# A change to a kernel

A Trainium2 kernel in raw Bass for eight cores. Each change is traced through the code before it is run; then its result is given, and at the end why.

## The inputs

From the reference program:

~~~python
kernel_name = 'mk_xattn_ffn_d1_seqx_r4_00b82a'
~~~

The reference program's inputs, by name, type and shape, before any split over the cores:

~~~text
x: float32 [8, 100, 512]
ctx_2048: float32 [8, 361, 512]
L0_xattn_Wq: float32 [512, 512]
L0_xattn_Wk: float32 [512, 512]
L0_xattn_Wv: float32 [512, 512]
L0_ffn_gate_w: float32 [16, 512]
L0_ffn_w_gate: float32 [16, 352, 512]
L0_ffn_w_up: float32 [16, 352, 512]
L0_ffn_w_down: float32 [16, 512, 352]
~~~

## The kernel

This version passes the check below. Parts that the changes do not touch are left out, as marked.

~~~python
import math
from contextlib import ExitStack
import concourse.bass as bass
from concourse import mybir
F32 = mybir.dt.float32
F32R = mybir.dt.float32r
F16 = mybir.dt.float16
I32 = mybir.dt.int32
ALU = mybir.AluOpType
ACT = mybir.ActivationFunctionType
AX = mybir.AxisListType
CORES = 8
P = 128
CHUNK = 512
# ... lines 15 to 17 left out
CONTEXT = 361
GUESS_SCALE = -0.5 * math.log(2.0) / 2 ** 23
GUESS_BIAS = 0.5 * math.log(2.0) * (127 - 0.043)
def xattn_moe_program(nc, head, ck_in, w_qv, w_moe, out):
    N, D = out.shape
    _, KT, CW = ck_in.shape
    M = CONTEXT
    E = (head.shape[1] - D - P) // KT
    UNITS = w_moe.shape[0]
    CHUNKS = UNITS // 3
    FE = CHUNKS * CHUNK // E
    FT = CHUNK // P
    H = 32
    HD = D // H
    HV = HD + 1
    MT = [(r, min(P, M - r)) for r in range(0, M, P)]
# ... lines 34 to 60 stand in the diff
    order.append((CHUNKS - 1, 2))
    unit_at = {unit: u for u, unit in enumerate(order)}
    with ExitStack() as ctx:
        def sem(name):
            return ctx.enter_context(nc.semaphore(name))
        def tensors(stack):
            return (lambda name, shape, dt=F32: stack.enter_context(nc.sbuf_tensor(name, shape, dt)),
                    lambda name, shape, dt=F32: stack.enter_context(nc.psum_tensor(name, shape, dt)))
        sb, _ = tensors(ctx)
        head_sb = sb("head_sb", [P, D + P + KT * E])
        x_in_sb, id32 = head_sb[0:N, 0:D], head_sb[:, D:D + P]
        gate_w = head_sb[:, D + P:].rearrange("p (k e) -> p k e", k=KT)
        id16 = sb("id16", [P, P], F16)
        x1 = sb("x1", [N, D])
# ... lines 75 to 104 stand in the diff
        q_stack = sb("q_stack", [N, H, 4, HD], F16)
        k_stack = [sb(f"k_stack{i}", [P, H, 4, HD], F16) for i in range(2)]
        kn = [sb(f"kn{i}", [P, D]) for i in range(3)]
        xt = sb("xt", [P, KT, N])
        stats_x, mv_x, rstd_xb = sb("stats_x", [N, 6]), sb("mv_x", [N, 2]), sb("rstd_xb", [N, 2])
        sq = [sb(f"sq{i}", [P, H, HV]) for i in range(2)]
        ms, guess, rinv = [sb(name, [P, len(ITEMS), H]) for name in ("ms", "guess", "rinv")]
        nt = [sb(f"nt{i}", [P, len(ITEMS), H]) for i in range(3)]
        proj_bytes = nc.sbuf_base - proj_base
        proj.close()
        sb, _ = tensors(ctx)
        parts += [[sb(f"w_hi{i}", [P, KT, CHUNK], F32R), sb(f"w_lo{i}", [P, KT, CHUNK], F32R)] for i in (4, 5)]
        att = ExitStack()
# ... lines 118 to 135 stand in the diff
        a_parts = [[sb(f"a_hi{i}", [P, FT, N], F32R), sb(f"a_lo{i}", [P, FT, N], F32R)] for i in range(2)]
        silu_g = [sb(f"silu_g{i}", [N, CHUNK]) for i in range(2)]
        act = [sb(f"act{i}", [N, CHUNK]) for i in range(2)]
        tail = ExitStack()
        _, ps = tensors(tail)
        ps("later_g_bank", [P, 2, 512])
        ht_bank = ps("ht_bank", [P, 2, 512])
        tail.close()
        _, ps = tensors(ctx)
        g_bank = ps("g_bank", [P, 2, 512])
        u_bank = ps("u_bank", [P, 2, 512])
        y_bank = ps("y_bank", [P, 512])
        lg_bank = ps("lg_bank", [P, 512])
        at_bank = ps("at_bank", [P, 2, 512])
        head_in = sem("head_in")
        ck_landed, wq_in, wv_in = [sem(f"ck_landed{k}") for k in range(KT)], [sem(f"wq_in{i}") for i in range(2)], [sem(f"wv_in{i}") for i in range(2)]
        raw_in = [sem(f"raw_in{i}") for i in range(RAW_ALL)]
        consts, id16_made, table_loaded = sem("consts"), sem("id16_made"), sem("table_loaded")
# ... lines 154 to 167 stand in the diff
        lg_done, lg_made, negm_made, pexp_made = sem("lg_done"), sem("lg_made"), sem("negm_made"), sem("pexp_made")
        gate_step, rest_made, cw_made = sem("gate_step"), sem("rest_made"), sem("cw_made")
        hi_made, hi_made_dve, lo_made = sem("hi_made"), sem("hi_made_dve"), sem("lo_made")
        g_done, u_done, d_done = sem("g_done"), sem("u_done"), sem("d_done")
        silu_made, act_made = sem("silu_made"), sem("act_made")
        at_done, a_hi_made, a_lo_made = sem("at_done"), sem("a_hi_made"), sem("a_lo_made")
        y_done, y_made, out_written = sem("y_done"), sem("y_made"), sem("out_written")
        block = ctx.enter_context(nc.Block())
        def wait(eng, semaphore, value):
            if value > 0:
                eng.wait_ge(semaphore, value)
        def carry_wait():
            nc.vector.memset(carrier[:, :], 0.0)
        def raw_index(u):
            if u < FIRST_LATER:
                return u % RAW
            n = (u - FIRST_LATER) % RAW_ALL
            return RAW + n if n < RAW_LATER else (FIRST_LATER + n - RAW_LATER) % RAW
        def raw_before(u):
            return max((n for n in range(u) if raw_index(n) == raw_index(u)), default=None)
        def wait_raw(eng, u):
            eng.wait_ge(raw_in[raw_index(u)], 16 * sum(raw_index(n) == raw_index(u) for n in range(u + 1)))
        def part(u, which):
            return parts[SLOT_ORDER[u % SLOTS]][which]
        def slot_free(eng, u):
# ... lines 193 to 203 stand in the diff
            pairs = slice(8 * r, 8 * r + 8)
            if ITEMS[p][0] == "k":
                r0 = MT[ITEMS[p][1]][0]
# ... lines 207 to 222 stand in the diff
            return (lg_bank[0:N, 0:D // 2], g_bank[0:N, CHUNKS % 2, 0:D // 2])[i]
        def segments(j):
            cuts = sorted({0, CHUNK} | {e * FE - j * CHUNK for e in range(E) if 0 < e * FE - j * CHUNK < CHUNK})
            return [(a, b, (j * CHUNK + a) // FE) for a, b in zip(cuts, cuts[1:])]
        @block.sync
        def _(sp):
            sp.dma_start(head_sb[:, :], head).then_inc(head_in, 16)
            for i in range(2):
                ks = slice(i * KT // 2, (i + 1) * KT // 2)
                sp.dma_start(w_q[:, ks, :], w_qv[0][:, ks, :]).then_inc(wq_in[i], 16)
            for k in range(KT):
                sp.dma_start(ck[:, k, :], ck_in[:, k, :]).then_inc(ck_landed[k], 16)
            for i in range(2):
                ks = slice(i * KT // 2, (i + 1) * KT // 2)
                sp.dma_start(w_v[:, ks, :], w_qv[1][:, ks, :]).then_inc(wv_in[i], 16)
            for u, (j, which) in enumerate(order):
                i, before = raw_index(u), raw_before(u)
                if before is not None:
                    sp.wait_ge(lo_made, before + 1)
                elif i >= RAW:
                    sp.wait_ge(scores_done, STEPS)
                elif i == RAW_V:
                    sp.wait_ge(wv_lo_made, 2)
# ... lines 246 to 252 stand in the diff
                sp.wait_ge(y_made, i + 1)
                sp.dma_start(out[:, cols], x1[:, cols]).then_inc(out_written, 16)
            sp.wait_ge(out_written, 2 * 16)
        @block.gpsimd
        def _(pool):
            nc.gpsimd.memset(minus_half[:, :], -0.5).then_inc(consts, 1)
            nc.gpsimd.memset(guess_bias[:, :], GUESS_BIAS).then_inc(consts, 1)
            nc.gpsimd.memset(ms[:, :, :], 1.0).then_inc(consts, 1)
            for i in range(2):
                nc.gpsimd.memset(sq[i][:, :, HD:HV], RMS_EPS).then_inc(consts, 1)
            pool.wait_ge(consts, 2)
            def layer_scale(rstd_b, var_made, scale_made):
# ... lines 265 to 278 stand in the diff
            nc.scalar.activation(neg_m[:, :], guess_bias[0:N, :], ACT.Exp).then_inc(table_loaded, 1)
            sc.wait_ge(table_loaded, 1)
            def split_hi(u):
                wait_raw(sc, u)
                slot_free(sc, u)
                nc.scalar.activation(part(u, 0)[:, :, :], raw[raw_index(u)][:, :, :], ACT.Copy).then_inc(hi_made, 1)
            def squares(p):
                rows = ROWS[p]
                sc.wait_ge(kq_done, p + 1)
                wait(sc, sums_made, p - 1)
                if p == 0:
                    sc.wait_ge(consts, CONSTS_SQ)
                nc.scalar.activation(sq[p % 2][0:rows, :, 0:HD], projected(p).rearrange("p (h d) -> p h d", d=HD),
                                     ACT.Square, scale=float(HD) ** -0.5).then_inc(sq_made, 1)
            def rsqrt_guess(b):
                items = slice(BATCHES[b].start, BATCHES[b].stop)
# ... lines 295 to 309 stand in the diff
                    last = nc.scalar.activation(dst, src, ACT.Copy)
                last.then_inc(evacuated[r], 1)
            def copy_v(t):
                rows = MT[t][1]
                sc.wait_ge(v_done, t + 1)
# ... lines 315 to 365 stand in the diff
                ks = slice(i * KT // 2, (i + 1) * KT // 2)
                nc.scalar.activation(h_parts[0][:, ks, :].rearrange("p k t -> p (k t)"), ht_bank[:, i, 0:KT // 2 * N],
                                     ACT.Copy).then_inc(h_hi_made, 1)
            for i in range(2):
                ks = slice(i * KT // 2, (i + 1) * KT // 2)
                sc.wait_ge(h_lo_made, i + 1)
                nc.scalar.activation(ht[:, ks, :].rearrange("p k t -> p (k t)"), ht_bank[:, i, 0:KT // 2 * N], ACT.Copy).then_inc(ht_made, 1)
            split_hi(4)
            sc.wait_ge(negm_made, 1)
            nc.scalar.activation(pexp[:, :], lg[:, :], ACT.Exp, bias=neg_m[:, :], accum_out=pinv[:, 0:1]).then_inc(pexp_made, 1)
            def act_hi(j):
                sc.wait_ge(at_done, j + 1)
                if j >= 2:
                    sc.wait_ge(d_done, j - 1)
                nc.scalar.activation(a_parts[j % 2][0][:, :, :].rearrange("p k t -> p (k t)"), at_bank[:, j % 2, 0:FT * N],
                                     ACT.Copy).then_inc(a_hi_made, 1)
            sc.wait_ge(rstd_h, 1)
# ... lines 383 to 395 left out
        def _(dve):
# ... lines 397 to 404 left out
            def sums(p):
                rows = ROWS[p]
                dve.wait_ge(sq_made, p + 1)
                if p == 0:
                    dve.wait_ge(consts, CONSTS_SQ)
                nc.vector.tensor_reduce(ms[0:rows, p, :], sq[p % 2][0:rows, :, :], AX.X, ALU.add).then_inc(sums_made, 1)
            def newton_steps(b):
# ... lines 412 to 414 left out
                wait(dve, rinv_made, b)
                nc.vector.tensor_tensor(nt[0][:, items, :], v, y, ALU.mult).then_inc(newton, 1)
                dve.wait_ge(newton, done + 1)
                nc.vector.scalar_tensor_tensor(nt[1][:, items, :], nt[0][:, items, :], -0.5, y, ALU.mult, ALU.mult).then_inc(newton, 1)
                dve.wait_ge(newton, done + 2)
                nc.vector.scalar_tensor_tensor(nt[2][:, items, :], nt[1][:, items, :], 1.5, y, ALU.add, ALU.mult).then_inc(newton, 1)
                dve.wait_ge(newton, done + 3)
                y = nt[2][:, items, :]
                nc.vector.tensor_tensor(nt[0][:, items, :], v, y, ALU.mult).then_inc(newton, 1)
                dve.wait_ge(newton, done + 4)
                nc.vector.scalar_tensor_tensor(nt[1][:, items, :], nt[0][:, items, :], -0.5, y, ALU.mult, ALU.mult).then_inc(newton, 1)
                dve.wait_ge(newton, done + 5)
                nc.vector.scalar_tensor_tensor(rinv[:, items, :], nt[1][:, items, :], 1.5, y, ALU.add, ALU.mult).then_inc(rinv_made, 1)
            def normed(p):
                rows = ROWS[p]
                wait(dve, p_lo_made, p - 2)
                dve.wait_ge(rinv_made, [p in items for items in BATCHES].index(True) + 1)
# ... lines 432 to 472 stand in the diff
                nc.vector.tensor_tensor(wv_parts[1][:, ks, :], w_v[:, ks, :], wv_parts[0][:, ks, :].bitcast(F32),
                                        ALU.subtract).then_inc(wv_lo_made, 1)
            nc.vector.memset(warm[:, :], 0.0).then_inc(warm_made, 1)
            nc.vector.memset(carrier[:, :], 0.0)
            dve.wait_ge(head_in, 16)
            nc.vector.bn_stats(stats_x[:, :], x_in_sb).then_inc(bn_x, 1)
            dve.wait_ge(bn_x, 1)
            carry_wait()
            nc.vector.bn_aggr(mv_x[:, :], stats_x[:, :]).then_inc(bn_x, 1)
            dve.wait_ge(bn_x, 2)
            nc.vector.tensor_scalar(rstd_xb[:, 0:1], mv_x[:, 1:2], LN_EPS, None, ALU.add).then_inc(var_x, 1)
            dve.wait_ge(rstd_x, 1)
# ... lines 485 to 525 stand in the diff
            nc.vector.tensor_scalar(rstd_hb[:, 0:1], mv_h[:, 1:2], LN_EPS, None, ALU.add).then_inc(var_h, 1)
            for i in range(2):
                dve.wait_ge(h_hi_made, i + 1)
                ks = slice(i * KT // 2, (i + 1) * KT // 2)
                nc.vector.tensor_tensor(h_parts[1][:, ks, :].rearrange("p k t -> p (k t)"), ht_bank[:, i, 0:KT // 2 * N],
                                        h_parts[0][:, ks, :].bitcast(F32).rearrange("p k t -> p (k t)"), ALU.subtract).then_inc(h_lo_made, 1)
            split_lo(3)
            dve.wait_ge(lg_done, 1)
            dve.wait_ge(rstd_h, 1)
            nc.vector.tensor_scalar(lg[:, :], lg_bank[0:N, 0:E], rstd_hb[:, 1:2], None, ALU.mult).then_inc(lg_made, 1)
# ... lines 536 to 539 left out
            nc.vector.tensor_scalar(neg_m[:, :], top_l[:, 0:1], -1.0, None, ALU.mult).then_inc(negm_made, 1)
# ... lines 541 to 543 left out
            dve.wait_ge(consts, CONSTS_TOP)
# ... lines 545 to 558 left out
            def act_lo(j):
                dve.wait_ge(a_hi_made, j + 1)
                a = a_parts[j % 2]
                nc.vector.tensor_tensor(a[1][:, :, :].rearrange("p k t -> p (k t)"), at_bank[:, j % 2, 0:FT * N],
                                        a[0][:, :, :].bitcast(F32).rearrange("p k t -> p (k t)"), ALU.subtract).then_inc(a_lo_made, 1)
            ahead = 4
            for j in range(CHUNKS):
                before = range(ahead, min(ahead + 1, UNITS))
                after = range(before.stop, min(before.stop + (2 if j > 0 else 1), UNITS))
# ... lines 568 to 574 left out
                wait(dve, at_done, j - 1)
                for a, b, e in segments(j):
                    last = nc.vector.scalar_tensor_tensor(act[j % 2][:, a:b], u_bank[0:N, j % 2, a:b], cw[:, e:e + 1],
                                                          silu_g[j % 2][:, a:b], ALU.mult, ALU.mult)
                last.then_inc(act_made, 1)
                for u in after:
                    split_lo(u)
# ... lines 582 to 588 stand in the diff
                nc.vector.tensor_tensor(x1[:, cols], x1[:, cols], last_y(i), ALU.add).then_inc(y_made, 1)
        @block.tensor
        def _(pe):
            def project_q():
                pe.wait_ge(xt_made, 1)
                for k in range(KT):
# ... lines 595 to 615 stand in the diff
            def stack_transposes(p):
                rows = ROWS[p]
                if ITEMS[p][0] == "q":
                    pe.wait_ge(p_lo_made, p + 1)
                else:
                    pe.wait_ge(k_doubled, ITEMS[p][1] + 1)
                for r in range(2):
                    wait(pe, evacuated[r], p)
                    for a in range(8):
                        h = 2 * (8 * r + a)
                        pair = stack(p)[0:rows, h:h + 2, :, :].rearrange("p h s d -> p (h s d)")
# ... lines 627 to 693 stand in the diff
                    k = i * KT // 2 + n
                    last = nc.tensor.transpose(ht_bank[:, i, n * N:(n + 1) * N], xhat[:, k * P:(k + 1) * P], id32[0:N, 0:N])
                last.then_inc(ht_done, 1)
            def gate_logits():
                pe.wait_ge(ht_made, 2)
                for k in range(KT):
                    last = nc.tensor.matmul(lg_bank[0:N, 0:E], ht[:, k, :], gate_w[:, k, :], start=(k == 0), stop=(k == KT - 1))
                last.then_inc(lg_done, 1)
            def hidden(j, which, bank, done):
                u = unit_at[(j, which)]
                pe.wait_ge(lo_made, u + 1)
                for i in range(2):
                    ks = range(i * KT // 2, (i + 1) * KT // 2)
                    if (j, which) == (0, 0):
                        pe.wait_ge(h_hi_made, i + 1)
                    for n, (a, b) in enumerate(CASES):
                        if (j, which) == (0, 0) and a == 1:
                            pe.wait_ge(h_lo_made, i + 1)
                        for k in ks:
                            last = nc.tensor.matmul(bank[0:N, j % 2, :], h_parts[a][:, k, :], part(u, b)[:, k, :],
# ... lines 714 to 717 left out
            def act_transposes(j):
                pe.wait_ge(act_made, j + 1)
                wait(pe, a_lo_made, j - 1)
                for f in range(FT):
                    last = nc.tensor.transpose(at_bank[:, j % 2, f * N:(f + 1) * N], act[j % 2][:, f * P:(f + 1) * P], id32[0:N, 0:N])
                last.then_inc(at_done, 1)
            def down(j, fs=range(FT)):
# ... lines 725 to 727 left out
                for f in fs:
                    for n, (a, b) in enumerate(CASES):
                        last = nc.tensor.matmul(y_bank[0:N, :], a_parts[j % 2][a][:, f, :], part(u, b)[:, f, :],
# ... lines 731 to 749 left out
            for i in range(2):
                for f in range(FT):
                    for n, (a, b) in enumerate(CASES):
                        last = nc.tensor.matmul(last_y(i), a_parts[(CHUNKS - 1) % 2][a][:, f, :],
# ... lines 754 to 756 left out
def kernel(x, ctx_2048, L0_xattn_Wq, L0_xattn_Wk, L0_xattn_Wv, L0_ffn_gate_w, L0_ffn_w_gate, L0_ffn_w_up, L0_ffn_w_down):
# ... lines 758 to 760 left out
    B, N, D = x.shape
    M = ctx_2048.shape[1]
    E, F, _ = L0_ffn_w_gate.shape
    KT, CHUNKS = D // P, E * F // CHUNK
# ... lines 765 to 769 left out
    keys = np.broadcast_to(k_major(kv[0::2]), (B, P, KT, D))
    ck = np.concatenate([keys, ctx_t, np.zeros((B, P, KT, -(D + M) % P), np.float32)], axis=3)
    tokens = np.concatenate([np.asarray(x), np.zeros((B, P - N, D), np.float32)], axis=1)
    consts = np.concatenate([np.eye(P, dtype=np.float32), k_major(L0_ffn_gate_w).reshape(P, KT * E)], axis=1)
# ... lines 774 to 788 left out
~~~

## The check

Each version is built for the chip and then run in the instruction-level simulator with its race detector on. The run must end, and the outputs must be finite and agree with the reference within bounds. A version can fail by a data race, a semaphore race, a deadlock, NaN or inf, wrong values, a read of memory that it has not written, or a refusal by the build. The simulator fills memory that was never written with NaN and refuses most reads of bytes that still belong to an earlier tile.

## Change 1, to the kernel above

~~~diff
--- before.py
+++ after.py
@@ -34,27 +34,28 @@
     MTS = len(MT)
     PAIRS = H // 2
     GH = 4
+    QUAD = 32
     HG = H // GH
-    STEP = [(g, t) for t in range(MTS) for g in range(4)]
-    STEP += [(g, t) for g in range(4, HG) for t in range(MTS)]
+    STEP = [((0, 1), 0), ((2, 3), 0), ((4, 5), 0), ((6, 7), 0), ((0, 1), 1), ((2, 3), 1)]
+    STEP += [((0, 1), 2), ((2, 3), 2), ((4, 5), 1), ((4, 5), 2), ((6, 7), 1), ((6, 7), 2)]
     STEPS = len(STEP)
-    LAST_STEP = [STEP.index((g, MTS - 1)) for g in range(HG)]
-    SB, PR = 3, 5
-    OUT_GROUPS = [range(0, 4), range(4, 6), range(6, 7), range(7, HG)]
+    PAIR = 2
+    OUTS = HG // PAIR
+    LAST_STEP = [max(s for s, (gs, _) in enumerate(STEP) if gs[0] == PAIR * b) for b in range(OUTS)]
+    SB, PR, OB = 2, 3, 2
     ITEMS = [("q", 0), ("k", 0), ("k", 1), ("k", 2)]
-    KQ_BANK = [3, 0, 1, 2]
     BATCHES = [range(0, 1), range(1, 2), range(2, 4)]
     ROWS = [N if kind == "q" else MT[t][1] for kind, t in ITEMS]
     CASES = [(0, 0), (0, 1), (1, 0)]
     RAW, RAW_LATER = 7, 2
-    RAW_CK, RAW_Q, RAW_V = 3, 5, 6
+    RAW_Q, RAW_V, RAW_CK = 3, 4, 5
     RAW_ALL = RAW + RAW_LATER
     FIRST_LATER = 10
-    SLOT_ORDER = [3, 4, 5, 0, 1, 2]
+    SLOT_ORDER = [2, 3, 4, 5, 0, 1]
     SLOTS = len(SLOT_ORDER)
-    SLOT_Q, SLOTS_PROJ = 3, (4, 5)
+    SLOTS_SPLIT, SLOTS_PROJ = (0, 1), (4, 5)
     HI_ON_DVE = (0, 1, 2)
-    assert D == KT * P == CHUNK and MTS == 3 and UNITS * CHUNK == 3 * E * FE and FT == KT and 4 * GH * HV <= CHUNK
+    assert D == KT * P == CHUNK and MTS == 3 and UNITS * CHUNK == 3 * E * FE and FT == KT and GH * QUAD == P and HV <= QUAD
     order = []
     for j in range(CHUNKS):
         order += [(j, 0), (j, 1)] + ([(j - 1, 2)] if j else [])
@@ -75,30 +76,29 @@
         xhat = sb("xhat", [N, D])
         ht = sb("ht", [P, KT, N])
         h_parts = [sb("h_hi", [P, KT, N], F32R), sb("h_lo", [P, KT, N], F32R)]
-        stats_h, mv_h, rstd_hb = sb("stats_h", [N, len(OUT_GROUPS), 6]), sb("mv_h", [N, 2]), sb("rstd_hb", [N, 2])
+        stats_h, mv_h, rstd_hb = sb("stats_h", [N, OUTS, 6]), sb("mv_h", [N, 2]), sb("rstd_hb", [N, 2])
         top_l, top_s = sb("top_l", [N, 8]), sb("top_s", [N, 8])
         neg_m, pinv = sb("neg_m", [N, 1]), sb("pinv", [N, 2])
         sc_ext = sb("sc_ext", [N, E + 2])
         minus_half, guess_bias = sb("minus_half", [P, 1]), sb("guess_bias", [P, 1])
         warm = sb("warm", [P, 512], F16)
         carrier = sb("carrier", [1, 1])
-        raw = [sb(f"raw{i}", [P, KT, CHUNK]) for i in range(RAW_CK)]
+        raw = [sb(f"raw{i}", [P, KT, CHUNK]) for i in range(RAW_Q)]
         staging = ExitStack()
         sb, _ = tensors(staging)
+        w_q, w_v = sb("w_q", [P, KT, D]), sb("w_v", [P, KT, D])
         ck = sb("ck", [P, KT, CW])
-        sb("ck_left", [P, 2 * KT * CHUNK - KT * CW])
-        w_q, w_v = sb("w_q", [P, KT, D]), sb("w_v", [P, KT, D])
         staging.close()
         sb, _ = tensors(ctx)
-        raw += [sb(f"raw{i}", [P, KT, CHUNK]) for i in range(RAW_CK, RAW)]
+        raw += [sb(f"raw{i}", [P, KT, CHUNK]) for i in range(RAW_Q, RAW)]
         split = ExitStack()
         sb, _ = tensors(split)
         wv_parts = [sb("wv_hi", [P, KT, D], F32R), sb("wv_lo", [P, KT, D], F32R)]
-        ck_parts = [sb("ck_hi", [P, KT, CW], F32R), sb("ck_lo", [P, KT, CW], F32R)]
+        c_parts = [sb("c_hi", [P, KT, M + M % 2], F32R), sb("c_lo", [P, KT, M + M % 2], F32R)]
         split.close()
         sb, _ = tensors(ctx)
         parts = [[sb(f"w_hi{i}", [P, KT, CHUNK], F32R), sb(f"w_lo{i}", [P, KT, CHUNK], F32R)] for i in range(4)]
-        probs = [sb(f"probs{i}", [P, GH * N]) for i in range(PR)]
+        probs = [sb(f"probs{i}", [P, PAIR, GH * N]) for i in range(PR)]
         lg, pexp, cw, rest = sb("lg", [N, E]), sb("pexp", [N, E]), sb("cw", [N, E]), sb("rest", [N, E + 2])
         proj_base, proj = nc.sbuf_base, ExitStack()
         sb, _ = tensors(proj)
@@ -118,18 +118,19 @@
         sb, ps = tensors(att)
         k_t = sb("k_t", [P, PAIRS, M], F16)
         q_blk = sb("q_blk", [P, PAIRS, 2 * N], F16)
-        v_ext = sb("v_ext", [P, MTS, H * HV])
+        v_ext = sb("v_ext", [P, MTS, H * HV + QUAD - HV])
+        o_t = sb("o_t", [P, HG, N])
         o_inv = sb("o_inv", [N, H])
-        kq_bank = ps("kq_bank", [P, 4, 512])
+        k0_bank, v0_bank = ps("k0_bank", [P, 512]), ps("v0_bank", [P, 512])
+        k1_bank, k2_bank = ps("k1_bank", [P, 512]), ps("k2_bank", [P, 512])
+        q_bank, v1_bank = ps("q_bank", [P, 512]), ps("v1_bank", [P, 512])
         tr_bank = [ps(f"tr_bank{i}", [P, 8 * P], F16) for i in range(2)]
-        v_bank = ps("v_bank", [P, 2, 512])
         att.close()
         banks = ExitStack()
         _, ps = tensors(banks)
-        s_bank = ps("s_bank", [P, SB, 512])
-        o_last = ps("o_last", [P, 512])
-        ps("tr_left", [P, 512])
-        o_bank = ps("o_bank", [P, 3, 512])
+        s_bank = ps("s_bank", [P, SB * PAIR, 512])
+        acc_bank = ps("acc_bank", [P, 2, 512])
+        o_bank = ps("o_bank", [P, OB, 512])
         banks.close()
         sb, ps = tensors(ctx)
         raw += [sb(f"raw{i}", [P, KT, CHUNK]) for i in range(RAW, RAW_ALL)]
@@ -154,14 +155,15 @@
         bn_x, var_x, rstd_x, xn_made = sem("bn_x"), sem("var_x"), sem("rstd_x"), sem("xn_made")
         xt_done, xt_made = sem("xt_done"), sem("xt_made")
         kq_done, v_done = sem("kq_done"), sem("v_done")
-        ck_hi_made, ck_lo_made = sem("ck_hi_made"), sem("ck_lo_made")
+        c_hi_made, c_lo_made = sem("c_hi_made"), sem("c_lo_made")
         wv_hi_made, wv_lo_made = sem("wv_hi_made"), sem("wv_lo_made")
         warm_made, sq_made, sums_made = sem("warm_made"), sem("sq_made"), sem("sums_made")
         guess_made, newton = sem("guess_made"), sem("newton")
-        rinv_made, kn_made, p_hi_made, p_lo_made = sem("rinv_made"), sem("kn_made"), sem("p_hi_made"), sem("p_lo_made")
+        rinv_made, kn_made, q_hi_made, k_hi_made, p_lo_made = sem("rinv_made"), sem("kn_made"), sem("q_hi_made"), sem("k_hi_made"), sem("p_lo_made")
         tr_done, k_doubled = sem("tr_done"), sem("k_doubled")
         evacuated = [sem(f"evacuated{r}") for r in range(2)]
         v_copied, scores_done, probs_made, pv_done = sem("v_copied"), sem("scores_done"), sem("probs_made"), sem("pv_done")
+        acc_copied, o_done = sem("acc_copied"), sem("o_done")
         o_inv_made, o_normed, x1_made = sem("o_inv_made"), sem("o_normed"), sem("x1_made")
         bn_h, var_h, rstd_h, hn_made = sem("bn_h"), sem("var_h"), sem("rstd_h"), sem("hn_made")
         ht_done, ht_made, h_hi_made, h_lo_made = sem("ht_done"), sem("ht_made"), sem("h_hi_made"), sem("h_lo_made")
@@ -193,11 +195,9 @@
             if u >= SLOTS:
                 j, which = order[u - SLOTS]
                 eng.wait_ge((g_done, u_done, d_done)[which], j + 1)
-            elif SLOT_ORDER[u] == SLOT_Q:
-                eng.wait_ge(kq_done, len(ITEMS))
             elif SLOT_ORDER[u] in SLOTS_PROJ:
                 eng.wait_ge(tr_done, 2 * len(ITEMS))
-            else:
+            elif SLOT_ORDER[u] in SLOTS_SPLIT:
                 eng.wait_ge(v_done, MTS)
         def turned(p, r):
             rows, src = ROWS[p], tr_bank[r][:, :].rearrange("p (a t) -> p a t", a=8)
@@ -207,16 +207,13 @@
                 return [(k_t[:, pairs, r0:r0 + rows], src[:, :, 0:rows])]
             return [(q_blk[64 * h:64 * h + 64, pairs, h * N:(h + 1) * N], src[64 * h:64 * h + 64, :, 0:N]) for h in range(2)]
         def v_product(t):
-            bank = v_bank[:, t, :] if t < 2 else kq_bank[:, KQ_BANK[0], :]
-            return bank[0:MT[t][1], :]
+            return (v0_bank, v1_bank, q_bank)[t][0:MT[t][1], :]
+        def projected(p):
+            return (q_bank, k0_bank, k1_bank, k2_bank)[p][0:ROWS[p], :]
         def stack(p):
             return q_stack if ITEMS[p][0] == "q" else k_stack[ITEMS[p][1] % 2]
-        def out_group(g):
-            return [g in groups for groups in OUT_GROUPS].index(True)
-        def o_sums(b):
-            return (o_bank[0:N, 1, :], o_bank[0:N, 2, :], o_bank[0:N, 0, :], o_last[0:N, :])[b]
-        def projected(p):
-            return kq_bank[0:ROWS[p], KQ_BANK[p], :]
+        def sums_of(g):
+            return acc_bank[:, 1 - g // 4, :], (g % 4) * N
         def hi_count(u):
             return sum((n in HI_ON_DVE) == (u in HI_ON_DVE) for n in range(u + 1))
         def last_y(i):
@@ -246,7 +243,8 @@
                 elif i == RAW_Q:
                     sp.wait_ge(kq_done, 1)
                 elif i >= RAW_CK:
-                    sp.wait_ge(ck_lo_made, KT)
+                    sp.wait_ge(kq_done, len(ITEMS))
+                    sp.wait_ge(c_lo_made, 2)
                 sp.dma_start(raw[i][:, :, :], w_moe[3 * j + which]).then_inc(raw_in[i], 16)
             for i in range(2):
                 cols = slice(i * D // 2, (i + 1) * D // 2)
@@ -265,14 +263,15 @@
                 pool.wait_ge(var_made, 1)
                 nc.gpsimd.tensor_tensor(rstd_b[:, 1:2], rstd_b[:, 0:1], minus_half[0:N, 0:1], ALU.pow).then_inc(scale_made, 1)
             nc.gpsimd.memset(q_blk[:, :, :], 0.0).then_inc(consts, 1)
-            nc.gpsimd.memset(v_ext[:, :, :].rearrange("p t (h v) -> p t h v", v=HV)[:, :, :, HD:HV], 1.0).then_inc(consts, 1)
+            nc.gpsimd.memset(v_ext[:, :, 0:H * HV].rearrange("p t (h v) -> p t h v", v=HV)[:, :, :, HD:HV], 1.0).then_inc(consts, 1)
+            nc.gpsimd.memset(v_ext[:, :, H * HV:], 0.0).then_inc(consts, 1)
             nc.gpsimd.memset(sc_ext[:, E:E + 1], -1.0).then_inc(consts, 1)
             nc.gpsimd.memset(sc_ext[:, E + 1:E + 2], -2.0).then_inc(consts, 1)
             nc.gpsimd.memset(top_s[:, TOP_K:TOP_K + 1], -1.0).then_inc(consts, 1)
             nc.gpsimd.memset(top_s[:, TOP_K + 1:8], -2.0).then_inc(consts, 1)
             layer_scale(rstd_xb, var_x, rstd_x)
             layer_scale(rstd_hb, var_h, rstd_h)
-        CONSTS_SQ, CONSTS_Q, CONSTS_V, CONSTS_TOP = 5, 6, 7, 11
+        CONSTS_SQ, CONSTS_Q, CONSTS_V, CONSTS_TOP = 5, 6, 8, 12
         @block.scalar
         def _(sc):
             sc.wait_ge(consts, 2)
@@ -295,15 +294,10 @@
                 sc.wait_ge(sums_made, items.stop)
                 nc.scalar.activation(guess[:, items, :], ms[:, items, :].bitcast(I32), ACT.Exp, scale=GUESS_SCALE,
                                      bias=guess_bias[:, :]).then_inc(guess_made, 1)
-            def part_hi(p):
-                rows = ROWS[p]
-                sc.wait_ge(kn_made, p + 1)
-                dst, src = stack(p)[0:rows, :, 0, :], kn[p % 3][0:rows, :].rearrange("p (h d) -> p h d", d=HD)
-                if ITEMS[p][0] == "q":
-                    dst, src = stack(p)[0:rows, :, 0:2, :], src.unsqueeze(2).broadcast_to([rows, H, 2, HD])
-                elif ITEMS[p][1] == 2:
-                    sc.wait_ge(tr_done, 2 * ITEMS.index(("k", 0)) + 2)
-                nc.scalar.activation(dst, src, ACT.Copy).then_inc(p_hi_made, 1)
+            def query_hi():
+                sc.wait_ge(kn_made, 1)
+                nc.scalar.activation(q_stack[:, :, 0:2, :], kn[0][0:N, :].rearrange("p (h d) -> p h d", d=HD).unsqueeze(2).broadcast_to([N, H, 2, HD]),
+                                     ACT.Copy).then_inc(q_hi_made, 1)
             def evacuate(p, r):
                 sc.wait_ge(tr_done, 2 * p + r + 1)
                 for dst, src in turned(p, r):
@@ -315,51 +309,58 @@
                 nc.scalar.activation(v_ext[0:rows, t, 0:H * HV].rearrange("p (h v) -> p h v", v=HV)[:, :, 0:HD], v_product(t).rearrange("p (h d) -> p h d", d=HD),
                                      ACT.Copy).then_inc(v_copied, 1)
             def exps(s):
-                rows = MT[STEP[s][1]][1]
+                rows, at = MT[STEP[s][1]][1], s % SB * PAIR
                 sc.wait_ge(scores_done, s + 1)
                 wait(sc, pv_done, s - PR + 1)
-                nc.scalar.activation(probs[s % PR][0:rows, :], s_bank[0:rows, s % SB, 0:GH * N], ACT.Exp,
+                nc.scalar.activation(probs[s % PR][0:rows, :, :], s_bank[0:rows, at:at + PAIR, 0:GH * N], ACT.Exp,
                                      scale=float(HD) ** -0.5).then_inc(probs_made, 1)
-            def context_keys_hi(k):
-                sc.wait_ge(ck_landed[k], 16)
-                nc.scalar.activation(ck_parts[0][:, k, :], ck[:, k, :], ACT.Copy).then_inc(ck_hi_made, 1)
+            def copy_acc(b):
+                sc.wait_ge(pv_done, LAST_STEP[b] + 1)
+                bank, at = sums_of(PAIR * b)
+                nc.scalar.activation(o_t[:, PAIR * b:PAIR * (b + 1), :].rearrange("p g t -> p (g t)"), bank[:, at:at + PAIR * N],
+                                     ACT.Copy).then_inc(acc_copied, 1)
+            def context_hi(i):
+                ks = slice(i * KT // 2, (i + 1) * KT // 2)
+                for k in range(i * KT // 2, (i + 1) * KT // 2):
+                    sc.wait_ge(ck_landed[k], 16)
+                nc.scalar.activation(c_parts[0][:, ks, :], ck[:, ks, D:D + M + M % 2], ACT.Copy).then_inc(c_hi_made, 1)
             def value_weights_hi(i):
                 ks = slice(i * KT // 2, (i + 1) * KT // 2)
                 sc.wait_ge(wv_in[i], 16)
                 nc.scalar.activation(wv_parts[0][:, ks, :], w_v[:, ks, :], ACT.Copy).then_inc(wv_hi_made, 1)
             sc.wait_ge(xt_done, 1)
-            nc.scalar.activation(xt[:, :, :].rearrange("p k t -> p (k t)"), v_bank[:, 0, 0:KT * N], ACT.Copy).then_inc(xt_made, 1)
-            context_keys_hi(0)
-            context_keys_hi(1)
+            nc.scalar.activation(xt[:, :, :].rearrange("p k t -> p (k t)"), v0_bank[:, 0:KT * N], ACT.Copy).then_inc(xt_made, 1)
             squares(0)
-            context_keys_hi(2)
+            context_hi(0)
             rsqrt_guess(0)
-            context_keys_hi(3)
-            part_hi(0)
+            context_hi(1)
+            query_hi()
+            squares(1)
             value_weights_hi(0)
+            rsqrt_guess(1)
             value_weights_hi(1)
-            squares(1)
             squares(2)
-            rsqrt_guess(1)
+            sc.wait_ge(consts, CONSTS_Q)
+            evacuate(0, 0)
+            evacuate(0, 1)
             squares(3)
-            part_hi(1)
             rsqrt_guess(2)
             copy_v(0)
-            sc.wait_ge(consts, CONSTS_Q)
-            evacuate(0, 1)
-            part_hi(2)
-            part_hi(3)
             evacuate(1, 1)
             exps(0)
             copy_v(1)
             exps(1)
             evacuate(2, 1)
             exps(2)
+            exps(3)
             copy_v(2)
-            exps(3)
             evacuate(3, 1)
             for s in range(4, STEPS):
                 exps(s)
+                for b in range(OUTS - 1):
+                    if s == LAST_STEP[b] + 2:
+                        copy_acc(b)
+            copy_acc(OUTS - 1)
             split_hi(3)
             for i in range(2):
                 sc.wait_ge(ht_done, i + 1)
@@ -432,41 +433,45 @@
                 nc.vector.tensor_tensor(kn[p % 3][0:rows, :].rearrange("p (h d) -> p h d", d=HD),
                                         projected(p).rearrange("p (h d) -> p h d", d=HD),
                                         rinv[0:rows, p, :].unsqueeze(2).broadcast_to([rows, H, HD]), ALU.mult).then_inc(kn_made, 1)
-            def part_lo(p):
-                rows = ROWS[p]
-                dve.wait_ge(p_hi_made, p + 1)
+            def query_lo():
+                dve.wait_ge(q_hi_made, 1)
+                nc.vector.tensor_tensor(q_stack[:, :, 2:4, :], kn[0][0:N, :].rearrange("p (h d) -> p h d", d=HD).unsqueeze(2).broadcast_to([N, H, 2, HD]),
+                                        q_stack[:, :, 0:2, :], ALU.subtract).then_inc(p_lo_made, 1)
+            def key_parts(p):
+                rows, t = ROWS[p], ITEMS[p][1]
                 src = kn[p % 3][0:rows, :].rearrange("p (h d) -> p h d", d=HD)
-                if ITEMS[p][0] == "q":
-                    nc.vector.tensor_tensor(stack(p)[0:rows, :, 2:4, :], src.unsqueeze(2).broadcast_to([rows, H, 2, HD]),
-                                            stack(p)[0:rows, :, 0:2, :], ALU.subtract).then_inc(p_lo_made, 1)
-                else:
-                    nc.vector.tensor_tensor(stack(p)[0:rows, :, 1, :], src, stack(p)[0:rows, :, 0, :], ALU.subtract).then_inc(p_lo_made, 1)
-                    dve.wait_ge(p_lo_made, p + 1)
-                    nc.vector.tensor_copy(stack(p)[0:rows, :, 2:4, :].rearrange("p h s d -> p h (s d)"),
-                                          stack(p)[0:rows, :, 0:2, :].rearrange("p h s d -> p h (s d)")).then_inc(k_doubled, 1)
+                dve.wait_ge(kn_made, p + 1)
+                if t == 2:
+                    dve.wait_ge(tr_done, 2 * ITEMS.index(("k", 0)) + 2)
+                nc.vector.tensor_copy(stack(p)[0:rows, :, 0, :], src).then_inc(k_hi_made, 1)
+                dve.wait_ge(k_hi_made, t + 1)
+                nc.vector.tensor_tensor(stack(p)[0:rows, :, 1, :], src, stack(p)[0:rows, :, 0, :], ALU.subtract).then_inc(p_lo_made, 1)
+                dve.wait_ge(p_lo_made, p + 1)
+                nc.vector.tensor_copy(stack(p)[0:rows, :, 2:4, :].rearrange("p h s d -> p h (s d)"),
+                                      stack(p)[0:rows, :, 0:2, :].rearrange("p h s d -> p h (s d)")).then_inc(k_doubled, 1)
             def evacuate(p, r):
                 dve.wait_ge(tr_done, 2 * p + r + 1)
                 for dst, src in turned(p, r):
                     last = nc.vector.tensor_copy(dst, src)
                 last.then_inc(evacuated[r], 1)
             def outputs(b):
-                groups = OUT_GROUPS[b]
-                heads = slice(groups[0] * GH, (groups[-1] + 1) * GH)
+                heads = slice(PAIR * GH * b, PAIR * GH * (b + 1))
                 cols = slice(heads.start * HD, heads.stop * HD)
-                dve.wait_ge(pv_done, LAST_STEP[groups[-1]] + 1)
-                acc = o_sums(b)[:, 0:(heads.stop - heads.start) * HV].rearrange("p (h v) -> p h v", v=HV)
+                dve.wait_ge(o_done, b + 1)
+                acc = o_bank[0:N, b % OB, 0:PAIR * P].rearrange("p (h v) -> p h v", v=QUAD)
                 nc.vector.reciprocal(o_inv[:, heads].unsqueeze(2), acc[:, :, HD:HV]).then_inc(o_inv_made, 1)
                 dve.wait_ge(o_inv_made, b + 1)
                 nc.vector.tensor_tensor(x1[:, cols].rearrange("p (h d) -> p h d", d=HD), acc[:, :, 0:HD],
-                                        o_inv[:, heads].unsqueeze(2).broadcast_to([N, len(groups) * GH, HD]), ALU.mult).then_inc(o_normed, 1)
+                                        o_inv[:, heads].unsqueeze(2).broadcast_to([N, PAIR * GH, HD]), ALU.mult).then_inc(o_normed, 1)
                 dve.wait_ge(o_normed, b + 1)
                 nc.vector.tensor_tensor(x1[:, cols], x1[:, cols], x_in_sb[:, cols], ALU.add).then_inc(x1_made, 1)
                 dve.wait_ge(x1_made, b + 1)
                 nc.vector.bn_stats(stats_h[:, b, :], x1[:, cols]).then_inc(bn_h, 1)
-            def context_keys_lo(k):
-                dve.wait_ge(ck_hi_made, k + 1)
-                nc.vector.tensor_tensor(ck_parts[1][:, k, :], ck[:, k, :], ck_parts[0][:, k, :].bitcast(F32),
-                                        ALU.subtract).then_inc(ck_lo_made, 1)
+            def context_lo(i):
+                ks = slice(i * KT // 2, (i + 1) * KT // 2)
+                dve.wait_ge(c_hi_made, i + 1)
+                nc.vector.tensor_tensor(c_parts[1][:, ks, :], ck[:, ks, D:D + M + M % 2], c_parts[0][:, ks, :].bitcast(F32),
+                                        ALU.subtract).then_inc(c_lo_made, 1)
             def value_weights_lo(i):
                 ks = slice(i * KT // 2, (i + 1) * KT // 2)
                 dve.wait_ge(wv_hi_made, i + 1)
@@ -485,41 +490,38 @@
             nc.vector.tensor_scalar(xhat[:, :], x_in_sb, mv_x[:, 0:1], rstd_xb[:, 1:2],
                                     ALU.subtract, ALU.mult).then_inc(xn_made, 1)
             nc.vector.tensor_copy(id16[:, :], id32).then_inc(id16_made, 1)
-            context_keys_lo(0)
-            context_keys_lo(1)
             sums(0)
-            context_keys_lo(2)
             newton_steps(0)
-            context_keys_lo(3)
             normed(0)
-            part_lo(0)
+            context_lo(0)
+            context_lo(1)
+            query_lo()
+            sums(1)
             value_weights_lo(0)
-            value_weights_lo(1)
-            sums(1)
             newton_steps(1)
             normed(1)
+            key_parts(1)
+            value_weights_lo(1)
             sums(2)
             sums(3)
-            part_lo(1)
             newton_steps(2)
             dve.wait_ge(consts, CONSTS_Q)
-            evacuate(0, 0)
+            evacuate(1, 0)
             normed(2)
             normed(3)
-            evacuate(1, 0)
-            part_lo(2)
-            part_lo(3)
+            key_parts(2)
+            key_parts(3)
             evacuate(2, 0)
             evacuate(3, 0)
             for u in HI_ON_DVE:
                 split_hi(u)
                 split_lo(u)
-            for b in range(len(OUT_GROUPS)):
+            for b in range(OUTS):
                 outputs(b)
-            dve.wait_ge(bn_h, len(OUT_GROUPS))
+            dve.wait_ge(bn_h, OUTS)
             carry_wait()
             nc.vector.bn_aggr(mv_h[:, :], stats_h[:, :, :].rearrange("p b s -> p (b s)")).then_inc(bn_h, 1)
-            dve.wait_ge(bn_h, len(OUT_GROUPS) + 1)
+            dve.wait_ge(bn_h, OUTS + 1)
             for i in range(2):
                 cols = slice(i * D // 2, (i + 1) * D // 2)
                 nc.vector.tensor_scalar(xhat[:, cols], x1[:, cols], mv_h[:, 0:1], None, ALU.subtract).then_inc(hn_made, 1)
@@ -582,7 +584,7 @@
             act_lo(CHUNKS - 1)
             dve.wait_ge(d_done, CHUNKS - 1)
             nc.vector.tensor_tensor(x1[:, :], x1[:, :], y_bank[0:N, :], ALU.add).then_inc(x1_made, 1)
-            dve.wait_ge(x1_made, len(OUT_GROUPS) + 1)
+            dve.wait_ge(x1_made, OUTS + 1)
             for i in range(2):
                 cols = slice(i * D // 2, (i + 1) * D // 2)
                 dve.wait_ge(y_done, i + 1)
@@ -595,21 +597,21 @@
                     pe.wait_ge(wq_in[2 * k // KT], 16)
                     last = nc.tensor.matmul(projected(0), xt[:, k, :], w_q[:, k, :], start=(k == 0), stop=(k == KT - 1))
                 last.then_inc(kq_done, 1)
-            def project_k(k, t):
+            def project_k(t, ks=range(KT)):
                 p = ITEMS.index(("k", t))
                 keys = slice(D + MT[t][0], D + MT[t][0] + MT[t][1])
-                pe.wait_ge(ck_lo_made, k + 1)
-                for n, (a, b) in enumerate(CASES):
-                    last = nc.tensor.matmul(projected(p), ck_parts[a][:, k, keys], ck_parts[b][:, k, 0:D],
-                                            start=(k == 0 and n == 0), stop=(k == KT - 1 and n == 2))
-                if k == KT - 1:
+                for k in ks:
+                    pe.wait_ge(ck_landed[k], 16)
+                    last = nc.tensor.matmul(projected(p), ck[:, k, keys], ck[:, k, 0:D], start=(k == 0), stop=(k == KT - 1))
+                if ks[-1] == KT - 1:
                     last.then_inc(kq_done, 1)
             def project_v(t, ks=range(KT)):
-                keys = slice(D + MT[t][0], D + MT[t][0] + MT[t][1])
+                r0, rows = MT[t]
                 for k in ks:
+                    pe.wait_ge(c_lo_made, 2 * k // KT + 1)
                     pe.wait_ge(wv_lo_made, 2 * k // KT + 1)
                     for n, (a, b) in enumerate(CASES):
-                        last = nc.tensor.matmul(v_product(t), ck_parts[a][:, k, keys], wv_parts[b][:, k, :],
+                        last = nc.tensor.matmul(v_product(t), c_parts[a][:, k, r0:r0 + rows], wv_parts[b][:, k, :],
                                                 start=(k == 0 and n == 0), stop=(k == KT - 1 and n == 2))
                 if ks[-1] == KT - 1:
                     last.then_inc(v_done, 1)
@@ -627,67 +629,88 @@
                         last = nc.tensor.transpose(tr_bank[r][:, a * P:a * P + rows], pair, id16[0:rows, 0:rows])
                     last.then_inc(tr_done, 1)
             def scores(s):
-                g, t = STEP[s]
+                gs, t = STEP[s]
                 r0, rows = MT[t]
-                if s < SB:
-                    pe.wait_ge(kn_made, KQ_BANK.index(s) + 1)
-                if g == 0:
+                if s == 0:
+                    pe.wait_ge(kn_made, 2)
+                    pe.wait_ge(v_copied, 1)
+                elif s == 1:
+                    pe.wait_ge(kn_made, len(ITEMS))
+                if gs[0] == 0:
                     for r in range(2):
                         pe.wait_ge(evacuated[r], ITEMS.index(("k", t)) + 1)
                 wait(pe, probs_made, s - SB + 1)
-                for a in range(GH // 2):
-                    pair = GH // 2 * g + a
-                    last = nc.tensor.matmul(s_bank[0:rows, s % SB, a * 2 * N:(a + 1) * 2 * N], k_t[:, pair, r0:r0 + rows],
-                                            q_blk[:, pair, :], start=True, stop=True)
+                for n, g in enumerate(gs):
+                    for a in range(GH // 2):
+                        pair = GH // 2 * g + a
+                        last = nc.tensor.matmul(s_bank[0:rows, s % SB * PAIR + n, a * 2 * N:(a + 1) * 2 * N], k_t[:, pair, r0:r0 + rows],
+                                                q_blk[:, pair, :], start=True, stop=True)
                 last.then_inc(scores_done, 1)
             def values(s):
-                g, t = STEP[s]
+                gs, t = STEP[s]
                 rows = MT[t][1]
-                b = out_group(g)
-                first = OUT_GROUPS[b][0]
                 pe.wait_ge(probs_made, s + 1)
-                if g == 0:
-                    pe.wait_ge(v_copied, t + 1)
-                for i in range(GH):
-                    col, at = (g * GH + i) * HV, ((g - first) * GH + i) * HV
-                    last = nc.tensor.matmul(o_sums(b)[:, at:at + HV], probs[s % PR][0:rows, i * N:(i + 1) * N],
-                                            v_ext[0:rows, t, col:col + HV], start=((g, t, i) == (first, 0, 0)),
-                                            stop=(t == MTS - 1), skip_group_check=True)
+                pe.wait_ge(v_copied, max(t + 1, 2 if gs[0] < 4 else 3))
+                for n, g in enumerate(gs):
+                    bank, at = sums_of(g)
+                    for i in range(GH):
+                        col = (g * GH + i) * HV
+                        last = nc.tensor.matmul(bank[i * QUAD:(i + 1) * QUAD, at:at + N], v_ext[0:rows, t, col:col + QUAD],
+                                                probs[s % PR][0:rows, n, i * N:(i + 1) * N], start=(g % 4 == 0 and t == 0),
+                                                stop=(t == MTS - 1), skip_group_check=True)
                 last.then_inc(pv_done, 1)
-            def keep_warm(n):
+            def turn(b):
+                pe.wait_ge(acc_copied, b + 1)
+                wait(pe, o_normed, b - OB + 1)
+                if b == 0:
+                    for r in range(2):
+                        pe.wait_ge(evacuated[r], len(ITEMS))
+                for n in range(PAIR):
+                    last = nc.tensor.transpose(o_bank[0:N, b % OB, n * P:(n + 1) * P], o_t[:, PAIR * b + n, :], id32)
+                last.then_inc(o_done, 1)
+            def keep_warm(n, bank):
                 pe.wait_ge(warm_made, 1)
                 for _ in range(n):
-                    nc.tensor.matmul(at_bank[:, 1, :], warm[:, 0:P], warm[:, :], start=True, stop=True)
-            keep_warm(16)
+                    nc.tensor.matmul(bank, warm[:, 0:P], warm[:, :], start=True, stop=True)
+            keep_warm(16, at_bank[:, 1, :])
             pe.wait_ge(xn_made, 1)
             pe.wait_ge(head_in, 16)
             for k in range(KT):
-                last = nc.tensor.transpose(v_bank[:, 0, k * N:(k + 1) * N], xhat[:, k * P:(k + 1) * P], id32[0:N, 0:N])
+                last = nc.tensor.transpose(v0_bank[:, k * N:(k + 1) * N], xhat[:, k * P:(k + 1) * P], id32[0:N, 0:N])
             last.then_inc(xt_done, 1)
             project_q()
-            for k in range(KT):
-                for t in range(MTS):
-                    project_k(k, t)
+            project_k(0, range(2))
+            project_k(1, range(2))
+            project_k(0, range(2, KT))
+            project_k(1, range(2, KT))
             pe.wait_ge(id16_made, 1)
             stack_transposes(0)
+            project_k(2)
             project_v(0)
+            stack_transposes(1)
             project_v(1)
-            stack_transposes(1)
-            project_v(2, range(KT // 2))
             pe.wait_ge(consts, CONSTS_V)
             scores(0)
+            project_v(2, range(1))
+            stack_transposes(2)
             scores(1)
-            project_v(2, range(KT // 2, KT))
-            stack_transposes(2)
+            values(0)
+            project_v(2, range(1, 2))
             scores(2)
-            for s in range(STEPS):
+            stack_transposes(3)
+            values(1)
+            scores(3)
+            project_v(2, range(2, KT))
+            scores(4)
+            for s in range(2, STEPS):
                 values(s)
-                if s + SB < STEPS:
-                    scores(s + SB)
-                if s == 2:
-                    stack_transposes(3)
-            pe.wait_ge(o_normed, 2)
-            keep_warm(8)
+                if s + 3 < STEPS:
+                    scores(s + 3)
+                for b in range(OUTS - 1):
+                    if s == LAST_STEP[b] + 2:
+                        turn(b)
+            turn(OUTS - 1)
+            keep_warm(8, g_bank[:, 1, :])
             for i in range(2):
                 pe.wait_ge(hn_made, i + 1)
                 for n in range(KT // 2):
~~~

### Trace

1. The hunks in diff order.
   - Constants: 12 two-group steps, `LAST_STEP`, SB=2, PR=3, OB=2; raw and slot orders change.
   - SBUF: staging becomes `w_q`, `w_v`, `ck`; `c_parts` replaces `ck_parts`; `probs` holds a pair of groups; `v_ext` gains 15 columns; `o_t` is new.
   - PSUM: six single banks and two `tr_bank`; overlays `s_bank` (4), `acc_bank` (2), `o_bank` (2).
   - Semaphores: `c_*`, `q_hi_made`, `k_hi_made`, `acc_copied`, `o_done`; `consts` totals move.
   - SP: raw waits. Pool: a tail memset. ACT: `query_hi`, `copy_acc`, a new order. DVE: `key_parts`, `outputs` from `o_bank`. PE: fp32 K projection, transposed `values`, `turn`, a new order.

2. PSUM map. In allocation order k0=0, v0=1, k1=2, k2=3, q=4, v1=5, tr0=6, tr1=7. The overlay gives `s_bank` 0-3, `acc_bank` 4-5, `o_bank` 6-7. Later g=0-1, u=2-3, y=4, lg=5, at=6-7. Does step 0 overwrite live projections? It writes banks 0 and 1 after `kn_made` 2 and `v_copied` 1. Step 1 writes banks 2 and 3 after `kn_made` 4. V tile 2 goes to `q_bank`, behind `scores(0)`, which waited for `kn_made` 2. Those hand-overs are ordered.

3. Staging. `w_q` lies on raw3, `w_v` on raw4, and `ck` (4*896*4 = 14336 bytes) on raw5-6. The SP branches wait for `kq_done` 1, `wv_lo_made` 2, and `kq_done` 4 with `c_lo_made` 2. All readers of `ck` (K matmuls, `context_hi`, `context_lo`) come before those counts. The split area holds `wv_parts` at 0-16384 and `c_parts` (11584 bytes) up to 27968, inside slots 0 and 1, which wait for `v_done` 3. Slots 2 and 3 carry no earlier tenant; slots 4 and 5 wait for `tr_done` 8.

4. Constants. Two, then `ms` 3, `sq` 5, `q_blk` 6, ones 7, tail 8, four more to 12. `CONSTS_V` = 8 and `CONSTS_TOP` = 12 agree. The last head starts at column 527 and reads to 559 = 544+15, all written by `copy_v`, the ones memset and the tail memset.

5. Early order and deadlock. ACT `evacuate(0, 0)` waits for `tr_done` 1, which needs `query_lo`, itself after `context_lo(1)`; `context_hi(1)` precedes `query_hi` on ACT, so the chain runs. `squares(3)` needs `kq_done` 4, from `project_k(2)` after `stack_transposes(0)`. DVE `sums(3)` waits on that and proceeds. `key_parts(3)` needs `tr_done` 4, from `stack_transposes(1)`, which needs `k_doubled` 1 and both `evacuated` at 1. No cycle appears.

6. Can ACT and DVE race on `evacuated[0]`? ACT adds the first increment. DVE `evacuate(1, 0)` waits for `tr_done` 3, whose transposes follow PE's wait for `evacuated[0]` at 1. The increments are ordered.

7. Middle steps. `scores(4)` needs `probs_made` 3 and `evacuated` 3; `exps(2)` needs `scores_done` 3, issued before `stack_transposes(3)`. `scores(6)` needs `evacuated` 4, from `evacuate(3, 1)` before `exps(4)`. `exps(11)` waits for `pv_done` 9, and PE supplies it. `scores_done`, `probs_made` and `pv_done` advance without a loop.

8. `values` writes `bank[i * QUAD:(i + 1) * QUAD, at:at + N]` with `start=(g % 4 == 0 and t == 0)`. Groups 0-3 are in bank 5, groups 4-7 in bank 4. Does a start wipe another group? Group 0 at step 0 starts each of the four quadrants, then groups 1-3 find clear bits and overwrite; group 4 at step 2 does so for bank 4. The Trainium skill's PSUM page says a first matmul clears bits over its bank and quadrants only, and that later groups in disjoint columns then overwrite. The sums are sound. `v_copied` 2 or 3 guards the earlier V tenants of banks 5 and 4.

9. `copy_acc` is the new PSUM reader. `LAST_STEP` = [6, 7, 9, 11]. ACT calls `copy_acc(0)` after `exps(8)`, (1) after `exps(9)`, (2) after `exps(11)`, then (3). Its wait is `sc.wait_ge(pv_done, LAST_STEP[b] + 1)`. For b=0 that is 7: values(6) is complete. But step 7 is `((2, 3), 2)`, also bank 5, columns 2N to 4N, in the same quadrants. Does anything put values(7) before the copy? `exps(8)` waits for `scores_done` 9, and `scores(8)` follows only values(5); its `pv_done` wait is 6. So values(7) may still write.

10. For b=2 the wait is `pv_done` 10, so values(9). Steps 10 and 11, `((6, 7), 1)` and `((6, 7), 2)`, write bank 4 at columns 2N to 4N, while ACT reads columns 0 to 2N of bank 4. PE's values(11) waits `pe.wait_ge(probs_made, s + 1)`, that is 12, which `exps(11)` raises. The next ACT instruction is `copy_acc(2)`. Both become ready from the same event, and nothing orders them. The bytes are disjoint, but bank and quadrants are the same. The Trainium skill's PSUM page says a TensorE write beside a ScalarE read in one bank and quadrant raises a collision even at disjoint columns. This is an unordered bank conflict.

11. Does a PE wait close it? `turn(2)` waits for `acc_copied` 3, but stands after values(11) in `if s == LAST_STEP[b] + 2`, too late. The removed layout gave each output group its own bank through `o_sums(b)`, and `ht` is copied only after `h_lo_made`, so sharing a bank between engines was kept apart there.

12. Remaining places. `turn(0)` waits for `evacuated` 4, so banks 6-7 are free; `turn(2)` waits for `o_normed` 1 before reusing slot 0. `keep_warm(8, g_bank[:, 1, :])` writes bank 1 after all `probs_made`. `o_t` is fully written on 128 partitions before its transposes. The late raw buffers span 16384 bytes from `k_t`; `k_t` and `q_blk` take 11552+64N of them, and only early-read `v_ext` columns can lie under the rest. `scores_done` 12 follows values(8).

13. Values, deadlock, constants and overlays all close. The open place is `copy_acc(0)` and above all `copy_acc(2)`, where ACT reads a bank that PE is still filling. The forecast is a PSUM bank conflict; the remaining doubt is whether the detector compares whole banks or bytes.

Verdict before the run: it fails with a data race (chance of passing: 27 in 100).

### Result

The version failed with a data race.

~~~text
PsumBankConflict: PSUM bank conflict (core 0): Activation READ(acc_bank) and the earlier PE WRITE(acc_bank) both use PSUM bank 5, partitions 0-31, and nothing orders them: the earlier instruction is PE instruction #237 and engine Activation is only synchronized with PE instructions through #228.
Prior Instruction I-1070 :  PE Matmult out=[dt.float32@acc_bank_set+812:[[1024, 32], [1, 100]]] in=[dt.float32@probs1_set+400:[[800, 105], [1, 100]], dt.float32@v_ext_set+1322:[[1677, 105], [1, 32]]] start_tensor_calc=False stop_tensor_calc=True tile_size=(128, 32) tile_position=(0, 0) 
Current Instruction I-230 : ACT Activation wait:S[pv_done]>=7 out=[dt.float32@o_t_set:[[800, 128], [1, 200]]] in=[dt.float32@acc_bank_set+512:[[1024, 128], [1, 200]], 0, 1, 0] func=ActivationFunctionType.Copy  update:S[acc_copied]++1
~~~

## Trying a fix

Step 9 found it: Activation's `pv_done` >= 7 belongs to `copy_acc(0)`, and PE #237, 105 rows at offset 812, is group 3 in `values(7)`. Step 10 names the same slip in bank 4. Each copy needs the last step of its bank, not of its pair.

~~~diff
--- before.py
+++ after.py
@@ -316,5 +316,5 @@
                                      scale=float(HD) ** -0.5).then_inc(probs_made, 1)
             def copy_acc(b):
-                sc.wait_ge(pv_done, LAST_STEP[b] + 1)
+                sc.wait_ge(pv_done, LAST_STEP[b // 2 * 2 + 1] + 1)
                 bank, at = sums_of(PAIR * b)
                 nc.scalar.activation(o_t[:, PAIR * b:PAIR * (b + 1), :].rearrange("p g t -> p (g t)"), bank[:, at:at + PAIR * N],
~~~

The waits become 8, 8, 12 and 12, so no later `values` writes a bank being copied. `values(7)` needs only `exps(7)`, before `copy_acc(0)`; `values(11)` needs `exps(11)`, before `copy_acc(2)`, and precedes `turn(2)` on PE, so no cycle forms. Counts and space stay the same. The first fault stopped the run early, so a later overlay or a left-out line may still hide one. Chance of passing: 85 in 100.

The patched version passed the check.

The run confirms that ordering each copy after its bank's last sums removes the reported conflict; it does not test bank 4's waits alone, and the patched version was not run on a chip. The patch cures the fault and gives up the copies' overlap with steps 7, 10 and 11. The forecast's "`values(7)` needs only `exps(7)`" leaves out a wait: `max(t + 1, 2 if gs[0] < 4 else 3)` also asks for `v_copied` 3, which `copy_v(2)` raises earlier on ACT, so still no cycle forms.

## Why change 1 failed

The deciding rule is in the Trainium skill's PSUM page: two engines that access one bank and quadrant at once collide even at disjoint columns. Before the change `o_sums(b)` gave each output group its own bank, and `outputs(b)` read it only after that group's last step. A run on the chip could go wrong too: wrong read data and an error status, if the accesses overlap in time (not run).

The trace in hindsight. Step 9 decided it and holds. Step 10's second conflict, in bank 4, follows from the code, but no run reported it; the patched version orders it too, by making `copy_acc(2)` wait for `pv_done` 12. Step 12 miscounts one overlay without harm: the message shows that N is 100, so `k_t` and `q_blk` take 17952 bytes, more than the 16384 of the late raw buffers, and no `v_ext` column lies under them.

The result settles step 13's doubt: between two engines in PSUM the detector compares whole banks and quadrants, since the reported bytes are disjoint.

To carry over. When a change packs several accumulation groups into one PSUM bank and another engine copies out one group, check that every matmul into the bank and quadrants it reads is ordered before or after the copy, not only that group's own matmuls.
